# A change to a kernel

A Trainium2 kernel in Tile. Each change is traced through the code before it is run; then its result is given, and at the end why.

## The inputs

From the reference program:

~~~python
kernel_name = 'mk_adj_resnorm_d4_adj_512_239d31'
~~~

The reference program's inputs, by name, type and shape:

~~~text
x: float32 [3327, 512]
adj: int32 [3327, 3327]
L0_gnn_W: float32 [8, 512, 64]
L0_gnn_a1: float32 [8, 64]
L0_gnn_a2: float32 [8, 64]
L1_gnn_W_self: float32 [512, 512]
L1_gnn_b_self: float32 [512]
L1_gnn_W_nb: float32 [512, 512]
L1_gnn_b_nb: float32 [512]
L1_gnn_W_comb: float32 [1024, 512]
L1_gnn_b_comb: float32 [512]
L2_gnn_W_nb: float32 [512, 512]
L2_gnn_b_nb: float32 [512]
L2_gnn_W_line: float32 [512, 512]
L2_gnn_b_line: float32 [512]
L3_gnn_W: float32 [4, 128, 128]
L3_gnn_a: float32 [4, 256]
~~~

## The kernel

This version passes the check below. Parts that the changes do not touch are left out, as marked.

~~~python
from contextlib import ExitStack
import concourse.bass as bass
import concourse.tile as tile
from concourse import mybir
from concourse.masks import make_identity
# ... lines 6 to 11 stand in the diff
U32 = mybir.dt.uint32
I16 = mybir.dt.int16
AF = mybir.ActivationFunctionType
ALU = mybir.AluOpType
AX = mybir.AxisListType
PSUM = bass.MemoryType.PSUM
DRAM = bass.MemoryType.DRAM
P = 128
BIG = 1e30
EPS = 1e-5
GAT_ALPHA = 0.2
SAGE_ALPHA = 0.01
KEEP = 64.0
@with_exitstack
def general_path(
    ctx: ExitStack,
    tc: tile.TileContext,
    x: bass.AP,
    adj: bass.AP,
    l0_w: bass.AP,
    l0_a1: bass.AP,
    l0_a2: bass.AP,
    l1_w_self: bass.AP,
    l1_b_self: bass.AP,
# ... lines 36 to 46 left out
):
    nc = tc.nc
    N, D = x.shape
    NB = (N + P - 1) // P
    NP = NB * P
# ... lines 52 to 55 left out
    const = ctx.enter_context(tc.tile_pool(name="const", bufs=1))
    dram = ctx.enter_context(tc.tile_pool(name="dram", bufs=1, space=DRAM))
# ... lines 58 to 86 left out
    def load_block(t, src, b):
        if src is not x:
# ... lines 89 to 102 left out
    def layernorm_store(fin, y, b, dst):
        st = fin.tile([P, 6], F32, name="st")
        nc.vector.bn_stats(st, y)
        mv = fin.tile([P, 2], F32, name="mv")
        nc.vector.bn_aggr(mv, st)
        rs = fin.tile([P, 1], F32, name="rs")
        nc.gpsimd.tensor_scalar(rs, mv[:, 1:2], EPS, 1.0, ALU.add, ALU.mult)
        nc.gpsimd.tensor_tensor(rs, rs, mhalf, ALU.pow)
        o = fin.tile([P, D], F32, name="o")
        nc.vector.tensor_scalar(o, y, mv[:, 0:1], rs, ALU.subtract, ALU.mult)
        if dst is not out:
# ... lines 114 to 117 left out
    def columns_to_rows(ps, pool, dst, cols, n):
        for c0 in range(0, n, P):
            k = min(P, n - c0)
            pt = ps.tile([P, P], F32, name="pt_rows", tag="tr")
            nc.tensor.transpose(pt[:k, :], cols[:, c0:c0 + k], ident)
            sb = pool.tile([P, P], F32, name="sb_rows")
            nc.vector.tensor_copy(sb[:k, :], pt[:k, :])
            nc.sync.dma_start(dst[c0:c0 + k, :], sb[:k, :])
    def gat(lname, src, dst, H, OUT, load_weights, first):
        FUSED = OUT < P
        M = OUT + 1 if FUSED else OUT
        HM = H * M
        with ExitStack() as lay:
            keep = lay.enter_context(tc.tile_pool(name=lname + "keep", bufs=1))
# ... lines 132 to 137 left out
            if first:
# ... lines 139 to 142 left out
            with tc.tile_pool(name=lname + "pw", bufs=1) as wp, \
                    tc.tile_pool(name=lname + "px", bufs=3) as xp, \
                    tc.tile_pool(name=lname + "pp", bufs=2, space=PSUM) as ps:
# ... lines 146 to 152 left out
                for b in range(NB):
# ... lines 154 to 167 left out
                    if first:
                        wb = xp.tile([P, H, M], F32, name="wb")
                        nc.vector.tensor_copy(wb[:, :, :OUT], pw)
                        if FUSED:
                            nc.gpsimd.memset(wb[:, :, OUT:M], 1.0)
# ... lines 173 to 177 left out
            with ExitStack() as pa:
                one = pa.enter_context(tc.tile_pool(name=lname + "a1", bufs=1))
                two = pa.enter_context(tc.tile_pool(name=lname + "a2", bufs=2))
# ... lines 181 to 184 left out
                for b in range(NB):
                    ab = two.tile([P, NP], I32, name="ab")
                    load_adj(ab, b)
                    mneg = one.tile([P, NP], BF16, name="mneg", bufs=1 if first else 2)
                    if first:
# ... lines 190 to 194 left out
                        near = one.tile([P, NP], BF16, name="near")
                        nc.vector.tensor_scalar(near, cum, KEEP, 2.0, ALU.is_le, ALU.add)
                        code = two.tile([P, NP], BF16, name="code")
                        nc.vector.tensor_mul(code, near, m)
# ... lines 199 to 215 left out
            with tc.tile_pool(name=lname + "s", bufs=2) as sp, \
                    tc.tile_pool(name=lname + "sp", bufs=2, space=PSUM) as ps:
# ... lines 218 to 222 left out
                columns_to_rows(ps, sp, uv_d, uv.rearrange("p h s b -> p (h s b)"), H * 2 * NB)
                if first:
                    cols = sp.tile([P, 3, NB], F32, name="cols")
                    nc.vector.tensor_scalar(cols[:, 0, :], deg, 0.0, None, ALU.is_equal)
# ... lines 227 to 230 left out
                    columns_to_rows(ps, sp, rows_d, cols.rearrange("p s b -> p (s b)"), 3 * NB)
            with ExitStack() as pm:
                one = pm.enter_context(tc.tile_pool(name=lname + "m1", bufs=1))
                two = pm.enter_context(tc.tile_pool(name=lname + "m2", bufs=2))
                tp = pm.enter_context(tc.tile_pool(name=lname + "mt", bufs=4))
                fin = pm.enter_context(tc.tile_pool(name=lname + "mf", bufs=2))
                if first:
# ... lines 238 to 242 left out
                with tc.tile_pool(name=lname + "cp", bufs=1, space=PSUM) as ps:
# ... lines 244 to 251 left out
                G = 512 // M
                for b0, nb in chunks(7):
                    W = nb * P
# ... lines 255 to 260 left out
                    for h in range(H):
# ... lines 262 to 268 left out
                        for j in range(NB):
# ... lines 270 to 276 left out
                            nc.scalar.activation(tw, tw, AF.Exp)
                            for s in range(2):
                                nc.tensor.matmul(acc[:M, s, :hw], wh[:, j, h * M:(h + 1) * M],
# ... lines 280 to 284 left out
                        for s in range(2):
                            nc.tensor.matmul(acc[:M, s, :hw], colsum[:, h * M:(h + 1) * M],
                                             empty[:, s * hw:(s + 1) * hw], start=False, stop=True)
                        ot = two.tile([P, 7 * P], F32, name="ot")
                        nc.scalar.copy(ot[:M, :W].rearrange("p (s i) -> p s i", s=2), acc[:M, :, :hw])
# ... lines 290 to 300 left out
                        for q0 in range(0, nb, G):
                            n = min(G, nb - q0)
                            pt = ps.tile([P, G, M], F32, name="pt", tag="tr")
                            for q in range(n):
                                nc.tensor.transpose(pt[:, q, :], ot[:M, (q0 + q) * P:(q0 + q + 1) * P],
                                                    ident[:M, :M])
                            if FUSED:
                                nc.vector.reciprocal(rden[:, q0:q0 + n], pt[:, :n, OUT:M])
                            nc.vector.tensor_mul(hb[:, q0:q0 + n, h, :], pt[:, :n, :OUT],
                                                 rden[:, q0:q0 + n].to_broadcast([P, n, OUT]))
                    for q in range(nb):
# ... lines 312 to 316 left out
                        nc.scalar.activation(e, e, AF.Exp)
# ... lines 318 to 321 left out
    def aggregate(lname, src, dst, edge, rrow, load_weights, dense):
        with ExitStack() as lay:
            one = lay.enter_context(tc.tile_pool(name=lname + "1", bufs=1))
            two = lay.enter_context(tc.tile_pool(name=lname + "2", bufs=2))
            three = lay.enter_context(tc.tile_pool(name=lname + "3", bufs=3))
            fin = lay.enter_context(tc.tile_pool(name=lname + "f", bufs=2))
            pa = lay.enter_context(tc.tile_pool(name=lname + "pa", bufs=1, space=PSUM))
            ps = lay.enter_context(tc.tile_pool(name=lname + "ps", bufs=2, space=PSUM))
# ... lines 330 to 333 left out
            for b0, nb in chunks(4):
                W = nb * P
# ... lines 336 to 347 left out
                at = two.tile([P, DC, 4 * P], F32, name="at")
                for c in range(DC):
                    nc.vector.tensor_mul(at[:, c, :W], acc[:, c, :W], rr[:, :W])
# ... lines 351 to 356 left out
                dense(one, fin, ps, weights, b0, nb, at, xt, xr, dst)
# ... lines 358 to 367 left out
    def l0_weights(wp, xp):
        H, _, OUT = l0_w.shape
# ... lines 370 to 393 left out
    def l1_dense(one, fin, ps, weights, b0, nb, at, xt, xr, dst):
        ws, wn, wc, bc, bs = weights
        W = nb * P
        comb = one.tile([P, 2 * DC, 4 * P], F32, name="comb")
        for s, (w, v) in enumerate(((ws, xt), (wn, at))):
# ... lines 399 to 424 left out
    def l2_dense(one, fin, ps, weights, b0, nb, at, xt, xr, dst):
        wn, wl, bn, bl = weights
        for q in range(nb):
            z = []
            for name, w, bias, v in (("xj", wn, bn, at), ("xi", wl, bl, xt)):
# ... lines 430 to 436 left out
                z.append(zz)
# ... lines 438 to 442 left out
    def l3_weights(wp, xp):
        H, K, OUT = l3_w.shape
        Q = OUT // 4
        raw = wp.tile([P, H, 4, Q], F32, name="raw")
        nc.sync.dma_start(raw.rearrange("p h s q -> p h (s q)"), l3_w.rearrange("h p o -> p h o"))
        neg = wp.tile([P, H, 4, Q], F32, name="neg")
        nc.vector.tensor_scalar(neg, raw, -1.0, None, ALU.mult)
        w = wp.tile([P, DC, H, OUT], F32, name="w")
        r, i, j, k = range(4)
        table = (((raw, r), (raw, i), (raw, j), (raw, k)),
                 ((neg, i), (raw, r), (raw, k), (neg, j)),
                 ((neg, j), (neg, k), (raw, r), (raw, i)),
                 ((neg, k), (raw, j), (neg, i), (raw, r)))
        for c in range(4):
            for s in range(4):
                part, at = table[c][s]
                nc.vector.tensor_copy(w[:, c, :, s * Q:(s + 1) * Q], part[:, :, at, :])
        a = wp.tile([P, 2, H, OUT], F32, name="a")
        for s in range(2):
            nc.sync.dma_start(a[:, s], bass.AP(tensor=l3_a.tensor, offset=l3_a.offset + s * OUT,
                                               ap=[[0, P], [2 * OUT, H], [1, OUT]]))
        return w, a
    gat("l3", xs_d[2], out, l3_w.shape[0], l3_w.shape[2], l3_weights, False)
HEAVY = ((0, 9, 14, 120, 9, 3), (9, 18, 14, 120, 9, 3), (18, 27, 14, 120, 9, 3))
CAPS = (0, 19, 15, 13, 11, 10, 10, 9, 9, 8, 8, 7, 7, 7, 7, 7, 6, 6, 6, 6, 6, 6, 6, 6, 5, 5)
SLOTS = (0, 48, 40, 40, 32, 32, 32, 32, 32) + (24,) * 17
SEGMENTS = (0, 16, 12, 10, 9, 8, 8, 8, 7, 7, 7, 7, 7, 6, 6, 6, 6, 6, 6, 6, 6, 6, 6, 6, 6, 6)
# ... lines 470 to 475 stand in the diff
        self.cuts, self.L, self.K, self.rounds, self.at = cuts, L, K, rounds, at
        self.idx = pool.tile([P, L], U32, name=f"idx{name}")
        self.dst = pool.tile([P, L], BF16, name=f"dst{name}")
        self.near = None
        self.nmid = pool.tile([P, 1], F32, name=f"nmid{name}")
class Banks:
    def __init__(self, rest, **pools):
# ... lines 483 to 488 stand in the diff
    def add(self, stages):
        self.live.append(stages)
    def step(self):
        for stages in list(self.live):
            if next(stages, self) is self:
                self.live.remove(stages)
    def drain(self, between=lambda: None):
        while self.live:
            self.step()
            between()
@with_exitstack
def sparse_path(ctx, tc, flag_i, x, adj, l0_w, l0_a1, l0_a2, l1_w_self, l1_b_self, l1_w_nb, l1_b_nb,
                l1_w_comb, l1_b_comb, l2_w_nb, l2_b_nb, l2_w_line, l2_b_line, l3_w, l3_a, out):
    nc = tc.nc
    N, D = x.shape
    NB = (N + P - 1) // P
    NP = NB * P
    LAST = N - (NB - 1) * P
    DC = D // P
    HW = NP // 2
    assert LAST == P - 1 and NB % 2 == 0
    def row(src, n, rows=P):
        return bass.AP(tensor=src.tensor, offset=src.offset, ap=[[0, rows], [1, n]])
    def pool_in(lay, name, bufs=1, **kw):
        return lay.enter_context(tc.tile_pool(name=name, bufs=bufs, reuse_waits="tile", **kw))
    const = pool_in(ctx, "s_const")
    dram = ctx.enter_context(tc.tile_pool(name="s_dram", bufs=1, space=DRAM))
    keep = pool_in(ctx, "s_keep")
    lists = []
    for b in range(NB):
        parts = HEAVY if b == 0 else ((0, SEGMENTS[b], CAPS[b], SLOTS[b], SEGMENTS[b], 1),)
        total = parts[-1][1]
        lists.append([])
        for q, (s0, s1, L, K, n, rounds) in enumerate(parts):
            cuts = [int(NP * ((s0 + (s1 - s0) * s / n) / total) ** 2) // 2 * 2 for s in range(n + 1)]
            cuts = [c for i, c in enumerate(cuts) if i in (0, n) or c >= 8 * rounds]
            lists[b].append(EdgeList(keep, f"{b}_{q}", cuts, L, K, rounds, sum(map(len, lists)) - 0))
    for l in lists[0]:
        l.near = keep.tile([P, l.L], BF16, name="near" + l.idx.name)
    NL = sum(map(len, lists))
# ... lines 529 to 531 left out
    first = [sum(chunks_of[1:b]) for b in range(NB + 1)]
    cnt = keep.tile([P, NL], F32, name="cnt")
    dgs = keep.tile([P, NL], F32, name="dgs")
# ... lines 535 to 540 left out
    def iota(name, n, dtype, step, base, mult, pool=const):
        t = pool.tile([P, n], dtype, name=name)
# ... lines 543 to 555 left out
    before = const.tile([P, P], F32, name="before")
# ... lines 557 to 567 left out
    H0, _, OUT0 = l0_w.shape
    H3, _, OUT3 = l3_w.shape
    ROWS = N + 2
    t0_d = dram.tile([ROWS, H0 * (OUT0 + 2)], F32, name="t0_d")
    t1_d = dram.tile([ROWS, 3 * D], BF16, name="t1_d")
    x1_d = dram.tile([NP, D], F32, name="x1_d")
    z1_d = dram.tile([NP, D], F32, name="z1_d")
    t2_d = dram.tile([ROWS, 3 * D], BF16, name="t2_d")
    t3_d = dram.tile([ROWS, H3 * (OUT3 + 2)], F32, name="t3_d")
# ... lines 577 to 585 left out
            nc.sync.dma_start(t[p0:p1], src_d[b * P + p0:b * P + p1, :])
    def transposed(pool, ps, src, xsum=None, b=0):
        pt = ps.tile([P, DC, P], F32, name="pt", tag="tr")
        for c in range(DC):
            nc.tensor.transpose(pt[:, c, :], src[:, c * P:(c + 1) * P], ident)
        xt = pool.tile([P, DC, P], F32, name="xt")
        if xsum is None:
            nc.scalar.copy(xt, pt)
            return xt
        n = LAST if b == NB - 1 else P
        for c in range(DC):
            nc.scalar.activation(xt[:, c, :n], pt[:, c, :n], AF.Identity, accum_out=xsum[:, c, b:b + 1])
        if n < P:
            nc.scalar.copy(xt[:, :, n:], pt[:, :, n:])
        return xt
    def times(ps, xt, w):
        po = ps.tile([P, D], F32, name="po")
        for c in range(DC):
            nc.tensor.matmul(po, xt[:, c, :], w[:, c], start=c == 0, stop=c == DC - 1)
        return po
    def moments(fin, y):
        st = fin.tile([P, 6], F32, name="st")
        nc.vector.bn_stats(st, y)
        mv = fin.tile([P, 2], F32, name="mv")
# ... lines 610 to 618 stand in the diff
        nc.scalar.copy(t3[:, 0], src)
        yield
        nc.vector.tensor_sub(t, src, t3[:, 0])
        yield
        nc.scalar.copy(t3[:, 1], t)
        yield
        nc.vector.tensor_sub(t3[:, 2], t, t3[:, 1])
    def scaled(o, y, mv, rs):
        nc.vector.tensor_scalar(o, y, mv[:, 0:1], rs, ALU.subtract, ALU.mult)
    def structure(big, mid, ps):
        abs_ = [[big.tile([P, HW], I32, name=f"ab{k}{s}") for s in range(2)] for k in range(1)]
        for ab in abs_:
            nc.gpsimd.memset(ab[1][:, HW - 1:], 0)
        def fetch(b):
            ab = abs_[b % len(abs_)]
            for s in range(2):
                w = min(HW, N - s * HW)
                if b == NB - 1:
                    nc.gpsimd.memset(ab[s][96:P, :], 0)
                for p0, p1 in rows_of(b):
                    nc.sync.dma_start(ab[s][p0:p1, :w], adj[b * P + p0:b * P + p1, s * HW:s * HW + w])
            return ab
        def masks(b, ab):
            ms = []
            for s in range(2):
                m = big.tile([P, HW], BF16, name="m", bufs=2)
                nc.scalar.activation(m, ab[s], AF.Sign, accum_out=half[:, s, b:b + 1])
                ms.append(m)
# ... lines 647 to 649 left out
        for b in range(NB):
# ... lines 651 to 655 left out
            if many:
                nc.vector.tensor_add(deg[:, b:b + 1], half[:, 0, b:b + 1], half[:, 1, b:b + 1])
                lone = mid.tile([P, 1], F32, name="lone")
                nc.vector.tensor_scalar(lone, deg[:, b:b + 1], 0.0, None, ALU.is_equal)
            seen = None
            for q, l in enumerate(lists[b]):
                L, K, cuts, rounds, a = l.L, l.K, l.cuts, l.rounds, l.at
                E = 1 if l.near is None else 2
                dg = dgs[:, a:a + 1]
# ... lines 665 to 669 left out
                for s in range(len(cuts) - 1):
# ... lines 671 to 676 left out
                    if s == (len(cuts) - 1) // 2:
                        if q == 0 and ab is not None:
# ... lines 679 to 704 left out
                if l.near is not None:
                    upto = mid.tile([P, 1], F32, name="upto", bufs=2)
                    if seen is None:
# ... lines 708 to 717 left out
                W = K + E + 1
                G = min(SPAN, 512 // W)
                for c0 in range(0, L, G):
                    g = min(G, L - c0)
                    u = mid.tile([P, g * P], BF16, name="u")
                    nc.vector.tensor_scalar(u, place[:, c0 * P:(c0 + g) * P], start, None, ALU.is_ge)
# ... lines 724 to 733 left out
                    off = mid.tile([P, g, 1], I16, name="off")
                    nc.vector.tensor_sub(off[:, :, 0], pos[:, c0:c0 + g], v[:, :, 1])
                    eq = mid.tile([P, g, K], I16, name="eq")
                    nc.vector.tensor_tensor(eq, slot[:, None, :K].to_broadcast([P, g, K]),
                                            off.to_broadcast([P, g, K]), ALU.is_equal)
                    nc.vector.tensor_mul(eq, eq, v[:, :, 1 + E:])
                    with nc.allow_low_precision(reason="whole numbers below 4096"):
                        nc.vector.tensor_reduce(l.idx[:, c0:c0 + g], eq, AX.X, ALU.add)
                    nc.vector.scalar_tensor_tensor(l.dst[:, c0:c0 + g], l.idx[:, c0:c0 + g], 0.0, v[:, :, 0],
                                                   ALU.is_gt, ALU.mult)
                    if l.near is not None:
                        nc.vector.tensor_sub(off[:, :, 0], pos[:, c0:c0 + g], v[:, :, 2])
                        nc.vector.scalar_tensor_tensor(l.near[:, c0:c0 + g], off[:, :, 0], -KEEP,
                                                       l.dst[:, c0:c0 + g], ALU.is_ge, ALU.mult)
            yield b
    def groups():
        for b in range(NB):
            at = 0
            for l in lists[b]:
                n = -(-l.L // GROUP)
                c0 = 0
                for k in range(n):
                    g = l.L // n + (k < l.L % n)
# ... lines 757 to 764 stand in the diff
                in_offset=bass.IndirectOffsetOnAxis(ap=l.idx[:, c0 + c:c0 + c + 1], axis=0))
        return t
# ... lines 767 to 775 stand in the diff
            self.table, self.H, self.OUT, self.w, self.wa, self.k = table, H, OUT, w, wa, k
            self.M = OUT + 2
            self.fall = keep.tile([P, 3 * H, NB], F32, name=name + "fall")
            self.own = keep.tile([P, 3, 2 * H, NB], BF16, name=name + "own")
            self.xsum = keep.tile([P, DC, NB], F32, name=name + "xsum")
        def products(self, ps, xt):
            pw = times(ps, xt, self.w)
            pf = ps.tile([P, 2 * self.H], F32, name="pf")
            for c in range(DC):
                nc.tensor.matmul(pf, xt[:, c, :], self.wa[:, c, :], start=c == 0, stop=c == DC - 1)
            return pw, pf
        def write(self, b, pool, pw, pf):
            H, OUT = self.H, self.OUT
            tb = pool.tile([P, H, self.M], F32, name="tg")
            nc.scalar.copy(tb[:, :, :OUT], pw.rearrange("p (h o) -> p h o", h=H))
            nc.vector.tensor_copy(self.fall[:, :2 * H, b], pf)
            nc.vector.tensor_copy(tb[:, :, OUT], pf[:, H:])
            nc.vector.tensor_scalar(tb[:, :, OUT + 1], pf[:, H:], GAT_ALPHA, None, ALU.mult)
            nc.vector.tensor_scalar(self.fall[:, 2 * H:, b], pf[:, H:], -1.0, None, ALU.mult)
            store(self.table, b, tb.rearrange("p h m -> p (h m)"), 2)
        def finish(self, pool, ps):
            H, OUT = self.H, self.OUT
            mean = pool.tile([1, H, self.M], F32, name="mean")
# ... lines 799 to 811 left out
            nc.vector.tensor_scalar(dg, ident[:2 * H, :2 * H], mc, None, ALU.mult)
            pb = ps.tile([P, 512], F32, name="pb", tag="tr")
            nc.tensor.matmul(pb[:, :2 * H], ones[:2 * H, :], dg, start=True, stop=True)
            bc = pool.tile([P, 2 * H], F32, name="bc")
            nc.vector.tensor_copy(bc, pb[:, :2 * H])
            nc.vector.tensor_copy(mean[:, :, OUT], bc[0:1, :H])
            nc.vector.tensor_scalar(mean[:, :, OUT + 1], bc[0:1, :H], GAT_ALPHA, None, ALU.mult)
            for r in range(2):
                nc.sync.dma_start(self.table[r:r + 1, :], mean.rearrange("p h m -> p (h m)"))
            f1 = self.fall[:, :H, :]
            sh = pool.tile([P, H, NB], F32, name="sh")
            nc.vector.tensor_tensor(sh, f1, bc[:, :H, None].to_broadcast([P, H, NB]), ALU.add)
            nc.vector.scalar_tensor_tensor(sh, sh, GAT_ALPHA, sh, ALU.mult, ALU.max)
            u = self.fall[:, H:2 * H, :]
            v = self.fall[:, 2 * H:, :]
            nc.vector.tensor_sub(u, f1, sh)
            nc.vector.scalar_tensor_tensor(v, f1, GAT_ALPHA, sh, ALU.mult, ALU.subtract)
            for _ in pieces(self.own, self.fall[:, H:, :]):
                pass
            sp = pool.tile([P, H], F32, name="sp")
            nc.vector.tensor_add(sp, bc[:, :H], bc[:, H:])
            mxs = pool.tile([P, 1], F32, name="mxs")
            nc.vector.tensor_reduce(mxs, sp, AX.X, ALU.max)
# ... lines 835 to 878 stand in the diff
            H, OUT = self.H, self.OUT
            hh = H // 2
            rden = fin.tile([P, 2, hh, 1], F32, name="rden")
            h = fin.tile([P, 2, hh, OUT], F32, name="h")
            for s in range(2):
                nc.vector.tensor_scalar(rden[:, s], acc[s][:, :, OUT:OUT + 1], 1e-30, None, ALU.max)
            nc.vector.reciprocal(rden, rden)
            for s in range(2):
                nc.vector.tensor_mul(h[:, s], acc[s][:, :, :OUT], rden[:, s].to_broadcast([P, hh, OUT]))
            hq = h.rearrange("p s h o -> p (s h o)")
            e = fin.tile([P, D], F32, name="e")
            nc.scalar.activation(e, hq, AF.Exp)
            yield
# ... lines 892 to 900 stand in the diff
            for s in range(2):
                pr = tmp.tile([P, H, OUT], F32, name="pr")
                nc.vector.tensor_mul(pr, w[:, c], a[:, s])
                nc.vector.tensor_reduce(wa[:, c, s * H:(s + 1) * H], pr, AX.X, ALU.add)
    wpool = pool_in(ctx, "s_w")
    w3 = wpool.tile([P, DC, H3, OUT3], F32, name="w3")
    wa3 = wpool.tile([P, DC, 2 * H3], F32, name="wa3")
    bias1 = wpool.tile([P, D], F32, name="bias1")
    zero = wpool.tile([1, 3 * D], BF16, name="zero")
    nc.gpsimd.memset(zero, 0.0)
    for r in range(2):
        nc.sync.dma_start(t1_d[r:r + 1, :], zero)
        nc.sync.dma_start(t2_d[r:r + 1, :], zero)
    lay = ExitStack()
    wlay = pool_in(lay, "l1w")
    wx = wlay.tile([P, DC, D], F32, name="wx")
    wn = wlay.tile([P, DC, D], F32, name="wn1")
    big = pool_in(lay, "l0big")
    code = iota("code", NP, U16, 1, 2, 0, big)
    mid = pool_in(lay, "l0mid")
    work = Stages()
    with ExitStack() as pro:
        wp = pool_in(pro, "l0pw")
        xp = pool_in(pro, "l0px", 2)
        ps2 = pool_in(pro, "l0pp2", 2, space=PSUM)
        ps1 = pool_in(pro, "l0pp1", 1, space=PSUM)
# ... lines 927 to 929 left out
        w0 = wp.tile([P, DC, H0, OUT0], F32, name="w0")
        for c in range(DC):
            nc.sync.dma_start(w0[:, c], l0_w[:, c * P:(c + 1) * P, :].rearrange("h p o -> p h o"))
        a0 = wp.tile([P, 2, H0, OUT0], F32, name="a0")
        for s, src in enumerate((l0_a1, l0_a2)):
            nc.sync.dma_start(a0[:, s].rearrange("p h o -> p (h o)"), row(src, H0 * OUT0))
        wa0 = wp.tile([P, DC, 2 * H0], F32, name="wa0")
        g0 = Gat("g0", t0_d, H0, OUT0, w0, wa0, 0)
        next(made)
        score_weights(wa0, xp, w0, a0, H0, OUT0)
# ... lines 940 to 948 left out
        def fused_weights():
# ... lines 950 to 966 left out
            pb = ps.tile([P, D], F32, name="po")
            for k in range(2 * DC):
                bb = wp.tile([P, P], F32, name="bb", bufs=2)
                nc.vector.tensor_copy(bb, bs[:, k].to_broadcast([P, P]))
                nc.tensor.matmul(pb, bb, wc[:, k, :], start=k == 0, stop=k == 2 * DC - 1)
            nc.vector.tensor_add(bias1, pb, bc)
        ready, whole = -1, True
        def more(n=1):
            nonlocal ready, whole
            for k in range(n):
                b = next(made, None)
                whole = b is not None or ready == NB - 1
                ready = ready if b is None else b
        fused = Stages()
        for t in range(NB):
            work.add(projection(t))
            work.step()
            more(2)
            if t == 4:
                fused.add(fused_weights())
            fused.step()
        work.drain(more)
        fused.drain(more)
# ... lines 990 to 996 stand in the diff
    banks.rest, banks.pools = ps, {}
    accs, xin = {}, {}
    def layer0(b, acc):
        work.add(layer0_end(b, acc))
    def layer0_end(b, acc):
        yield
        e, mv, rs = yield from g0.summed(fin, acc, xin.pop(b))
        x1 = fin.tile([P, D], F32, name="x1", bufs=2)
        scaled(x1, e, mv, rs)
        store(x1_d, b, x1)
        xt = transposed(fin, ps, x1)
        yield
        tb = fin.tile([P, D], F32, name="tb", bufs=2)
        t3 = fin.tile([P, 3, D], BF16, name="t3", bufs=2)
        for _ in pieces(t3, tb, times(ps, xt, wn)):
            pass
        store(t1_d, b, t3.rearrange("p s d -> p (s d)"), 2)
        yield
        zb = fin.tile([P, D], F32, name="tb", bufs=2)
        nc.scalar.copy(zb, times(ps, xt, wx))
        store(z1_d, b, zb)
    for item in groups():
        b, at = item[0], item[4]
        while ready < b:
            more()
        if at == 0:
            xin[b] = fin.tile([P, D], F32, name="xb", bufs=3)
            load(xin[b], x, b)
        work.add(g0.group(item, pools, accs, layer0))
        more()
        work.step()
        more()
    assert ready == NB - 1
    work.drain()
    lay.close()
    ctx.enter_context(tc.manual_schedule())
    xpool = pool_in(ctx, "s_x")
    xres = [xpool.tile([P, D], F32, name=f"xres{b}") for b in range(NB)]
    nc.vector.tensor_add(deg, half[:, 0, :], half[:, 1, :])
    nc.vector.tensor_scalar(rdeg, deg, 1.0, None, ALU.max)
# ... lines 1037 to 1045 stand in the diff
        if at == 0:
            accs[b] = pacc.tile([P, D], F32, name="acc")
        for c in range(g):
# ... lines 1049 to 1054 stand in the diff
        wp = pool_in(lay, "l2w")
        wn2 = wp.tile([P, DC, D], F32, name="wn2")
        wl2 = wp.tile([P, DC, D], F32, name="wl2")
        bn = wp.tile([P, D], F32, name="bn")
# ... lines 1059 to 1065 stand in the diff
        late = []
        def transposed_weights():
            for src, o in ((l2_w_nb, wn2), (l2_w_line, wl2)):
                for k in range(DC):
                    raw = fin.tile([P, D], F32, name="raw")
                    nc.sync.dma_start(raw, src[k * P:(k + 1) * P, :])
                    yield
                    pt = ps.tile([P, DC, P], F32, name="pt", tag="tr")
                    for c in range(DC):
                        nc.tensor.transpose(pt[:, c, :], raw[:, c * P:(c + 1) * P], ident)
                    nc.scalar.copy(o[:, :, k * P:(k + 1) * P], pt)
        def score_parts():
            Q = OUT3 // 4
            raw3 = wp.tile([P, H3, 4, Q], F32, name="raw3")
            nc.sync.dma_start(raw3.rearrange("p h s q -> p h (s q)"), l3_w.rearrange("h p o -> p h o"))
            a3 = wp.tile([P, 2, H3, OUT3], F32, name="a3")
            for s in range(2):
                nc.sync.dma_start(a3[:, s], bass.AP(tensor=l3_a.tensor, offset=l3_a.offset + s * OUT3,
                                                    ap=[[0, P], [2 * OUT3, H3], [1, OUT3]]))
            yield
            neg3 = wp.tile([P, H3, 4, Q], F32, name="neg3")
            nc.vector.tensor_scalar(neg3, raw3, -1.0, None, ALU.mult)
            r, i, j, k = range(4)
            signs = (((raw3, r), (raw3, i), (raw3, j), (raw3, k)),
                     ((neg3, i), (raw3, r), (raw3, k), (neg3, j)),
                     ((neg3, j), (neg3, k), (raw3, r), (raw3, i)),
                     ((neg3, k), (raw3, j), (neg3, i), (raw3, r)))
            for c in range(4):
                yield
                for s in range(4):
                    part, at = signs[c][s]
                    nc.vector.tensor_copy(w3[:, c, :, s * Q:(s + 1) * Q], part[:, :, at, :])
            yield
            score_weights(wa3, wp, w3, a3, H3, OUT3)
        def layer1(b, acc):
            work.add(layer1_end(b, acc))
        def layer1_end(b, acc):
            yield
            zb = xin.pop(b)
            y = fin.tile([P, D], F32, name="e")
            nc.vector.scalar_tensor_tensor(y, acc, rdeg[:, b:b + 1], zb, ALU.mult, ALU.add)
# ... lines 1107 to 1115 stand in the diff
            xt = transposed(xts, ps, x2)
            yield
            po = times(ps, xt, wn2)
            yield
            tb = fin.tile([P, D], F32, name="tb")
            nc.vector.tensor_add(tb, po, bn)
            t3 = fin.tile([P, 3, D], BF16, name="t3")
            own = own_part(b, xt)
            if b < NB - LATE:
                work.add(own)
            else:
                late.append(own)
            yield from pieces(t3, tb)
            store(t2_d, b, t3.rearrange("p s d -> p (s d)"), 2)
        def own_part(b, xt):
            yield
            po = times(ps, xt, wl2)
            yield
            xi = fin.tile([P, D], F32, name="xi")
            nc.vector.tensor_add(xi, po, bl)
            nc.vector.scalar_tensor_tensor(xi, xi, SAGE_ALPHA, xi, ALU.mult, ALU.max)
            nc.vector.tensor_add(xres[b], xi, xres[b])
        prep = transposed_weights()
        for k in range(2 * DC + 1):
            next(prep, None)
        work.add(score_parts())
        for item in groups():
            b, at = item[0], item[4]
            if at == 0:
# ... lines 1145 to 1151 stand in the diff
            if late and len(late) + len(work.live) < LATE + 2:
                work.add(late.pop(0))
# ... lines 1154 to 1162 stand in the diff
        ps = Banks(ps1, po=ps2)
        g3 = Gat("g3", t3_d, H3, OUT3, w3, wa3, 1)
        def layer2(b, acc):
            work.add(layer2_end(b, acc))
        def layer2_end(b, acc):
            yield
            y = fin.tile([P, D], F32, name="e")
            nc.scalar.mul(y, acc, rnear if b == 0 else rdeg[:, b:b + 1])
            yield
# ... lines 1172 to 1180 stand in the diff
            yield
            pw, pf = g3.products(ps, xt)
# ... lines 1183 to 1194 stand in the diff
            work.add(layer3_end(b, acc))
        def layer3_end(b, acc):
            yield
            e, mv, rs = yield from g3.summed(fin, acc, xres[b])
            o = fin.tile([P, D], F32, name="o")
            nm = fin.tile([P, 1], F32, name="nm")
            nc.vector.scalar_tensor_tensor(nm, mv[:, 0:1], -1.0, rs, ALU.mult, ALU.mult)
            nc.scalar.activation(o, e, AF.Identity, bias=nm, scale=rs)
            store(out, b, o)
        def verdict():
            yield
            bad = fin.tile([P, 2, NL], F32, name="bad")
            nc.vector.memset(bad, 0.0)
            n0 = len(HEAVY)
            found = fin.tile([P, NB], F32, name="found")
            nc.vector.tensor_copy(found[:, 1:], cnt[:, n0:])
            nc.vector.tensor_reduce(found[:, 0:1], cnt[:, :n0], AX.X, ALU.add)
            nc.vector.tensor_tensor(bad[:, 0, :NB], deg, found, ALU.not_equal)
            nc.vector.tensor_add(bad[:, 1, :], starts, dgs)
            room = fin.tile([P, NL], F32, name="room")
            for ls in lists:
                for l in ls:
                    nc.gpsimd.memset(room[:, l.at:l.at + 1], float(l.L * P))
# ... lines 1218 to 1224 left out
            pt = pools[3].tile([P, GROUP, 2, H3], F32, name="pe")
            nc.tensor.matmul(pt[0:1, 0, 0, 0:1], tot[:, 0:1], ones[:, 0:1], start=True, stop=True)
            nc.vector.tensor_copy(flag_i, pt[0:1, 0, 0, 0:1])
        work.add(verdict())
        for item in groups():
            work.add(g3.group(item, pools, accs, layer3, sall))
            work.step()
        work.drain()
@with_exitstack
def kernel_body(ctx: ExitStack, tc: tile.TileContext, *args):
    nc = tc.nc
    pool = ctx.enter_context(tc.tile_pool(name="flagp", bufs=1))
# ... lines 1237 to 1245 left out
def kernel(**inputs):
# ... lines 1247 to 1249 left out
    from concourse import mybir as _mybir
    from concourse.bass_utils import run_bass_kernel_spmd as _run
    nc = _bacc.Bacc("TRN2", target_bir_lowering=False, num_devices=1)
    arrays, args = {}, []
    for name in _INS:
        a = _np.ascontiguousarray(inputs[name])
        arrays[f"in_{name}_dram"] = a
        args.append(nc.dram_tensor(f"in_{name}_dram", a.shape, _mybir.dt.from_np(a.dtype), kind="ExternalInput").ap())
    for i, (shape, dtype) in enumerate(_OUTS):
        dt = _mybir.dt.from_np(_np.dtype(dtype))
        args.append(nc.dram_tensor(f"out_{i}_dram", shape, dt, kind="ExternalOutput").ap())
# ... lines 1261 to 1265 left out
~~~

## The check

Each version is built for the chip and then run in the instruction-level simulator with its race detector on. The run must end, and the outputs must be finite and agree with the reference within bounds. A version can fail by a data race, a semaphore race, a deadlock, NaN or inf, wrong values, a read of memory that it has not written, or a refusal by the build. The simulator fills memory that was never written with NaN and refuses most reads of bytes that still belong to an earlier tile. Tile gives a tile its slot at its first write; tiles of one tag take their slots in the order in which the code first writes them, while other ready work may be reordered; a deadlock over slots is found when the kernel is built.

## Change 1, to the kernel above

~~~diff
--- before.py
+++ after.py
@@ -6,6 +6,7 @@
 from concourse._compat import with_exitstack
 F32 = mybir.dt.float32
 BF16 = mybir.dt.bfloat16
+FP8 = mybir.dt.float8e4
 I32 = mybir.dt.int32
 I8 = mybir.dt.int8
 U16 = mybir.dt.uint16
@@ -470,6 +471,7 @@
 GROUP = 4
 SPAN = 10
 LATE = 4
+AHEAD = 2
 RANGE = 60.0
 class EdgeList:
     def __init__(self, pool, name, cuts, L, K, rounds, at):
@@ -483,6 +485,18 @@
         self.rest, self.pools = rest, pools
     def tile(self, *args, **kw):
         return self.pools.get(kw.get("tag", kw["name"]), self.rest).tile(*args, **kw)
+class Ring:
+    def __init__(self, pool, n, width, dtype):
+        self.n, self.at, self.live = n, 0, []
+        self.t = pool.tile([P, n, width], dtype, name="gt")
+    def take(self, g):
+        at = self.at if self.at + g <= self.n else 0
+        self.at = at + g
+        assert all(at + g <= a or a + n <= at for a, n in self.live)
+        self.live.append((at, g))
+        return self.t[:, at:at + g, :]
+    def done(self):
+        self.live.pop(0)
 class Stages:
     def __init__(self):
         self.live = []
@@ -610,9 +624,12 @@
         nc.vector.bn_aggr(mv, st)
         return mv
     def rstd(fin, mv):
+        for _ in range(AHEAD):
+            yield
         rs = fin.tile([P, 1], F32, name="rs")
         nc.gpsimd.tensor_scalar(rs, mv[:, 1:2], EPS, 1.0, ALU.add, ALU.mult)
         nc.gpsimd.tensor_tensor(rs, rs, mhalf, ALU.pow)
+        yield
         return rs
     def pieces(t3, t, src=None):
         src = t if src is None else src
@@ -757,8 +774,8 @@
                     yield b, l, c0, g, at
                     c0 += g
                     at += g
-    def gather(pool, table, l, c0, g, width, dtype=F32):
-        t = pool.tile([P, GROUP, width], dtype, name="gt")
+    def gather(ring, table, l, c0, g):
+        t = ring.take(g)
         for c in range(g):
             nc.gpsimd.indirect_dma_start(
                 out=t[:, c, :], out_offset=None, in_=table[:, :],
@@ -767,9 +784,10 @@
     def kept(sall, b, at, g):
         return None if sall is None or b == 0 else sall[:, first[b] + at:first[b] + at + g, :]
     def select(pool, which, c0, g, dtype=F32, s=None):
+        kw = {} if s is None else dict(saturate=False)
         s = pool.tile([P, GROUP, P], dtype, name="sel") if s is None else s
         nc.vector.tensor_tensor(s[:, :g, :], lane1[:, None, :].to_broadcast([P, g, P]),
-                                which[:, c0:c0 + g, None].to_broadcast([P, g, P]), ALU.is_equal)
+                                which[:, c0:c0 + g, None].to_broadcast([P, g, P]), ALU.is_equal, **kw)
         return s
     class Gat:
         def __init__(self, name, table, H, OUT, w, wa, k):
@@ -835,44 +853,47 @@
             nc.vector.tensor_scalar(spread[:, self.k:self.k + 1], mxs, RANGE, None, ALU.is_gt)
         def group(self, item, pools, accs, done, sall=None):
             b, l, c0, g, at = item
-            gp, sp, pacc, pone = pools
+            ring, sp, pacc, pone = pools
             H, OUT, M = self.H, self.OUT, self.M
             hh = H // 2
-            G = gather(gp, self.table, l, c0, g, H * M)
+            G = gather(ring, self.table, l, c0, g)
             far = sp.tile([P, GROUP * P], I16, name="far")
             nc.scalar.activation(far[:, :g * P], place[:, c0 * P:(c0 + g) * P], AF.Abs, bias=l.nmid, scale=2.0)
             yield
             have = kept(sall, b, at, g)
+            ds = sp.tile([P, GROUP * P], BF16, name="ds")
+            nc.vector.tensor_scalar(ds[:, :g * P], far[:, :g * P], dgs[:, l.at:l.at + 1], None, ALU.is_lt)
+            yield
+            pe = pone.tile([P, GROUP, 2, H], F32, name="pe")
+            for c in range(g):
+                for k in range(3):
+                    nc.tensor.matmul(pe[:, c], ds[:, c * P:(c + 1) * P], self.own[:, k, :, b],
+                                     start=k == 0, stop=k == 2)
+            yield
+            sc = sp.tile([P, GROUP, 2, H], F32, name="sc")
+            Gh = G.rearrange("p c (h m) -> p c h m", m=M)
+            nc.vector.tensor_tensor(sc[:, :g], pe[:, :g], Gh[:, :, :, OUT:].rearrange("p c h s -> p c s h"), ALU.add)
+            nc.vector.tensor_tensor(sc[:, :g, 0], sc[:, :g, 0], sc[:, :g, 1], ALU.max)
+            w = pone.tile([P, GROUP, H], F32, name="w")
+            nc.scalar.activation(w[:, :g], sc[:, :g, 0], AF.Exp)
+            nc.scalar.activation(Gh[:, :, :, OUT], sc[:, :g, 0], AF.Exp)
             if have is None:
                 S = select(sp, l.dst, c0, g)
             else:
                 S = sp.tile([P, GROUP, P], F32, name="sel")
                 nc.scalar.copy(S[:, :g], have)
-            ds = sp.tile([P, GROUP * P], BF16, name="ds")
-            nc.vector.tensor_scalar(ds[:, :g * P], far[:, :g * P], dgs[:, l.at:l.at + 1], None, ALU.is_lt)
-            pe = pone.tile([P, GROUP, 2, H], F32, name="pe")
-            for c in range(g):
-                for k in range(3):
-                    nc.tensor.matmul(pe[:, c], ds[:, c * P:(c + 1) * P], self.own[:, k, :, b],
-                                     start=k == 0, stop=k == 2)
-            yield
-            sc = sp.tile([P, GROUP, 2, H], F32, name="sc")
-            Gh = G[:, :g, :].rearrange("p c (h m) -> p c h m", m=M)
-            nc.vector.tensor_tensor(sc[:, :g], pe[:, :g], Gh[:, :, :, OUT:].rearrange("p c h s -> p c s h"), ALU.add)
-            nc.vector.tensor_tensor(sc[:, :g, 0], sc[:, :g, 0], sc[:, :g, 1], ALU.max)
-            w = pone.tile([P, GROUP, H], F32, name="w")
-            nc.scalar.activation(w[:, :g], sc[:, :g, 0], AF.Exp)
-            nc.scalar.activation(Gh[:, :, :, OUT], sc[:, :g, 0], AF.Exp)
-            yield
-            Gc = G[:, :g, :].rearrange("p c (h m) -> p (c h) m", m=M)
+            yield
+            Gc = G.rearrange("p c (h m) -> p (c h) m", m=M)
             nc.vector.tensor_mul(Gc[:, :, :OUT], Gc[:, :, :OUT],
                                  w[:, :g].rearrange("p c (h o) -> p (c h) o", o=1).to_broadcast([P, g * H, OUT]))
+            yield
             if at == 0:
                 accs[b] = [pacc.tile([P, hh, M], F32, name="acc") for s in range(2)]
             for c in range(g):
                 for s in range(2):
                     nc.tensor.matmul(accs[b][s], S[:, c, :], G[:, c, s * hh * M:(s + 1) * hh * M],
                                      start=at + c == 0, stop=at + c == chunks_of[b] - 1)
+            ring.done()
             if at + g == chunks_of[b]:
                 done(b, accs.pop(b))
         def summed(self, fin, acc, xb):
@@ -892,9 +913,7 @@
             nc.vector.scalar_tensor_tensor(hq, hq, 0.0, xb, ALU.max, ALU.add)
             nc.vector.scalar_tensor_tensor(e, e, 1.0, hq, ALU.min, ALU.add)
             mv = moments(fin, e)
-            yield
-            rs = rstd(fin, mv)
-            yield
+            rs = yield from rstd(fin, mv)
             return e, mv, rs
     def score_weights(wa, tmp, w, a, H, OUT):
         for c in range(DC):
@@ -990,7 +1009,7 @@
         g0.finish(xp, ps)
         while not whole:
             more()
-    pools = (pool_in(lay, "l0g", 5), pool_in(lay, "l0s", 2),
+    pools = (Ring(pool_in(lay, "l0g"), 28, H0 * (OUT0 + 2), F32), pool_in(lay, "l0s", 2),
              pool_in(lay, "l0pa", 4, space=PSUM), pool_in(lay, "l0p1", 1, space=PSUM))
     fin = pool_in(lay, "l0f")
     ps = pools[3]
@@ -1037,9 +1056,9 @@
     nc.vector.tensor_scalar(rnear, rdeg[:, 0:1], KEEP, None, ALU.min)
     nc.vector.reciprocal(rdeg, rdeg)
     nc.vector.reciprocal(rnear, rnear)
-    def mean_group(item, table, near, gp, sp, pacc, accs, done, sall=None):
+    def mean_group(item, table, near, ring, sp, pacc, accs, done, sall=None):
         b, l, c0, g, at = item
-        G = gather(gp, table, l, c0, g, 3 * D, BF16)
+        G = gather(ring, table, l, c0, g)
         yield
         S = select(sp, l.near if near and l.near is not None else l.dst, c0, g, BF16, kept(sall, b, at, g))
         yield
@@ -1049,6 +1068,7 @@
             for k in range(3):
                 nc.tensor.matmul(accs[b], S[:, c, :], G[:, c, k * D:(k + 1) * D],
                                  start=at + c + k == 0, stop=k == 2 and at + c == chunks_of[b] - 1)
+        ring.done()
         if at + g == chunks_of[b]:
             done(b, accs.pop(b))
     with ExitStack() as lay:
@@ -1059,7 +1079,7 @@
         nc.sync.dma_start(bn, row(l2_b_nb, D))
         bl = wp.tile([P, D], F32, name="bl")
         nc.sync.dma_start(bl, row(l2_b_line, D))
-        gp, sp = pool_in(lay, "l1g", 4), pool_in(lay, "l1s", 3)
+        ring, sp = Ring(pool_in(lay, "l1g"), 16, 3 * D, BF16), pool_in(lay, "l1s", 3)
         fin = pool_in(lay, "l1f", 2)
         pacc, ps = pool_in(lay, "l1pa", 2, space=PSUM), pool_in(lay, "l1ps", 2, space=PSUM)
         xts = pool_in(lay, "l1xt", LATE + 2)
@@ -1107,9 +1127,7 @@
             nc.vector.tensor_add(y, y, bias1)
             nc.vector.scalar_tensor_tensor(y, y, 0.0, xres[b], ALU.max, ALU.add)
             mv = moments(fin, y)
-            yield
-            rs = rstd(fin, mv)
-            yield
+            rs = yield from rstd(fin, mv)
             x2 = xres[b]
             scaled(x2, y, mv, rs)
             yield
@@ -1145,7 +1163,7 @@
                 load(xres[b], x1_d, b)
                 xin[b] = fin.tile([P, D], F32, name="zb", bufs=3)
                 load(xin[b], z1_d, b)
-            work.add(mean_group(item, t1_d, False, gp, sp, pacc, accs, layer1))
+            work.add(mean_group(item, t1_d, False, ring, sp, pacc, accs, layer1))
             work.step()
         while work.live:
             work.step()
@@ -1154,9 +1172,9 @@
         for own in late:
             work.add(own)
         work.drain()
-    sall = pool_in(ctx, "s_all").tile([P, first[NB], P], BF16, name="sall")
+    sall = pool_in(ctx, "s_all").tile([P, first[NB], P], FP8, name="sall")
     with ExitStack() as lay:
-        gp, sp = pool_in(lay, "l2g", 4), pool_in(lay, "l2s", 3)
+        ring, sp = Ring(pool_in(lay, "l2g"), 20, 3 * D, BF16), pool_in(lay, "l2s", 3)
         fin = pool_in(lay, "l2f", 2)
         pacc, ps2 = pool_in(lay, "l2pa", 2, space=PSUM), pool_in(lay, "l2p2", 2, space=PSUM)
         ps1 = pool_in(lay, "l2p1", 1, space=PSUM)
@@ -1172,9 +1190,7 @@
             nc.vector.scalar_tensor_tensor(y, y, SAGE_ALPHA, y, ALU.mult, ALU.max)
             nc.vector.tensor_add(y, y, xres[b])
             mv = moments(fin, y)
-            yield
-            rs = rstd(fin, mv)
-            yield
+            rs = yield from rstd(fin, mv)
             scaled(xres[b], y, mv, rs)
             yield
             xt = transposed(fin, ps, xres[b], g3.xsum, b)
@@ -1183,12 +1199,12 @@
             yield
             g3.write(b, fin, pw, pf)
         for item in groups():
-            work.add(mean_group(item, t2_d, True, gp, sp, pacc, accs, layer2, sall))
+            work.add(mean_group(item, t2_d, True, ring, sp, pacc, accs, layer2, sall))
             work.step()
         work.drain()
         g3.finish(fin, ps)
     with ExitStack() as lay:
-        pools = (pool_in(lay, "l3g", 5), pool_in(lay, "l3s", 3),
+        pools = (Ring(pool_in(lay, "l3g"), 28, H3 * (OUT3 + 2), F32), pool_in(lay, "l3s", 3),
                  pool_in(lay, "l3pa", 4, space=PSUM), pool_in(lay, "l3p1", 2, space=PSUM))
         fin = pool_in(lay, "l3f", 2)
         def layer3(b, acc):
~~~

### Trace

1. The hunks in order.
- `FP8 = mybir.dt.float8e4` and `AHEAD = 2`: new names.
- `class Ring`: one SBUF tile `gt` of n rows with a FIFO list `live`.
- `rstd` becomes a generator with two leading yields and one trailing yield.
- `gather` takes its rows from a ring.
- `select` passes `saturate=False` when it writes into `sall`.
- `Gat.group` is cut into six stages, and `S` is made later.
- `summed`, `layer1_end` and `layer2_end` use `yield from rstd`.
- Rings replace the `gt` pools: 28, 16, 20 and 28 rows.
- `mean_group` uses the ring and calls `ring.done()`.
- `sall` goes from BF16 to FP8.

2. Sizes. `CAPS` has 26 entries, so NB = 26. `table` in `l3_weights` indexes c up to 4, so DC = 4, D = 512. With GROUP = 4, L = 19 gives groups 4,4,4,4,3; L = 7 gives 4,3; L = 6 gives 3,3; L = 5 gives 3,2. No block has fewer than two groups, so late blocks end two steps apart.

3. Does the ring assert ever fire in layers 0 and 3? One group is added per `work.step()`. `step` walks the live list oldest first. The stages are: 0 gather and `far`; 1 `ds`; 2 `pe`; 3 `sc`, `w`, the second Exp, `S`; 4 the multiply; 5 the matmuls and `ring.done()`. At step i+5 group i calls `done()` before group i+5 calls `take`. Four older groups of at most 4 rows remain (16), the new one needs 4, and a wrap wastes at most 3 rows: 23, against 28. The assert holds at the first wrap and at every later one.

4. The ring in layers 1 and 2. `mean_group` takes at stage 0 and calls `done()` at stage 2, so one older group is live at a take: 4 + 4 + 3 = 11, within 16 and 20. Every group has the same number of yields, so `live.pop(0)` removes the finishing group's own entry.

5. Does a gather overwrite rows still being read? `take` hands out rows only after the old group's matmuls were emitted, so the write follows the last read in code order. All of it is one tile's access history, where Tile draws the WAR edge. Rows read are exactly rows gathered: `G` is now the slice of g rows, and `for c in range(g)` writes each whole row. Nothing unwritten is read.

6. Slots inside `group`, with `sp` of 2 bufs in layer 0 and `pone` of 1. `far` is written at step i, read at i+1. `ds` is written at i+1, read at i+2, before group i+2 writes its own. `pe` is written at i+2, read at i+3 by group i, which steps ahead of group i+1's `pe` write. `w` is written at i+3, read at i+4, ahead of group i+1's write. `S` is written at i+3, read at i+5; group i+2 writes its `sel` at i+5, after group i in list order. Two bufs suffice. Layer 3 has 3 and 2, which is more.

7. Order of values inside `group`. `sc` reads `Gh[..., OUT:]`, then Exp overwrites `Gh[..., OUT]`, then the multiply scales the columns `:OUT` and the matmul reads all columns. Moving `S` changes no operand. `w` lies in PSUM; ScalarE writes it and VectorE reads it as the one PSUM input of `tensor_mul`. The Trainium skill's PSUM page allows one PSUM tensor input per VectorE instruction, and `G` is SBUF.

8. `rstd` as a generator. A caller left on the plain call would get a generator object as `rs`. The callers are `summed`, `layer1_end`, `layer2_end`; each now has `rs = yield from rstd(fin, mv)`. `layernorm_store` computes its own `rs`. Layers 0 and 3 get it through `summed`.

9. Slots of the longer tails. `manual_schedule` is entered after layer 0, so from there on a slot's last read should precede its reuse in code order. Let a block's last group finish at step s.
- Layer 1: `e` is written at s+2, read by `scaled` at s+5. Block b+2 writes its `e` at s+6. Two bufs hold.
- Layer 2: `y` is written at s+2, moments at s+3, `rs` at s+5, `scaled` at s+6. Block b+2 has s+4, so its `y` is written at s+6: a tie. Block b's generator stands earlier in `live`, so its `scaled` is emitted first. `mv` is written at s+3, and b+2 writes at s+7.
- Layer 3: `e` is written at s+2, last read by `nc.scalar.activation(o, e, ...)` at s+6; block b+2's Exp into `e` is also at s+6 and again after it. The margin is zero, but the order is right.

10. Layer 1's late parts. Could several `own_part` calls ask for `po` together, with 2 bufs? Put s = 0 for block 25. Late entries arrive at steps 2, 4, 6, 8. The condition `len(late) + len(work.live) < LATE + 2` lets them in after steps 3, 5, 6, 8, so their `po` is written at steps 5, 7, 8, 10 and read one step on. The main `po` of blocks 24 and 25 is written at steps 5 and 7. At most two are alive; at step 8 both older ones are read before own 24 writes. `late` is empty when the loop ends. `xts` with 6 bufs: `xt(25)` reuses block 19's, which is not a late one.

11. Layer 0 has `fin` with one buf, and `e` of b+1 comes in code at s+4 while `scaled` of b is at s+6. Is that a deadlock? Here Tile may reorder: `e(b+1)` waits on `scaled(b)`, which needs only block b's `rs`, `mv` and `x1`. Per tag, first writes still run in block order, so the printed tails make no cycle. `xb` with 3 bufs: block b+3's load waits on block b's `hq` line, which needs nothing of b+3. The `tr` and `po` slots shared with `structure` run in one direction, since `structure` is not seen to read a layer 0 result; its PSUM lines are partly left out.

12. FP8 `sall`. Its values are results of `is_equal`, 0 or 1, exact in this format. For b = 0 `kept` returns None, so `S` is BF16 there. Elsewhere the stationary operand is fp8 and the moving one bf16. The Trainium skill says fp8 without DoubleRow runs at bf16 speed; it does not say whether the two may be mixed, though neither is fp32. Layer 3 widens it by `nc.scalar.copy(S[:, :g], have)`. Each slice from `first[b] + at` is written in layer 2 before layer 3 reads it. Whether `tensor_tensor` takes `saturate` is a builder matter, open here.

13. Space. `sall` covers 205 chunks: 52480 bytes become 26240. The layer 2 ring grows from 16 to 20 rows of 3072 bytes, 12288 more, so layer 2 shrinks on balance. Layer 3 gains 8 rows of a little over 2 KiB, less than `sall` frees. Layer 0 gains about 17 KiB without that relief; its total cannot be formed, as `big` and `mid` are partly left out. PSUM in layer 0 is unchanged: 4 banks of `acc`, plus `pe`, `w`, `tr`, `po`.

14. Weighing. No step found a fault. Left open are the fp8 with bf16 matmul, the keyword, and layer 0's space, all of which would be build refusals. The riskiest new access is the reuse of ring rows by a gather, closed by `assert all(at + g <= a or a + n <= at for a, n in self.live)` with `ring.done()` after the matmuls. The forecast is a pass.

Verdict before the run: it passes the check (chance of passing: 81 in 100).

### Result

The version passed the check. It also gave the right result on a Trainium2 chip.

## Why change 1 passed

A near version produced NaN or inf:

~~~text
NonfiniteError: dt.float32@h_3404_set:[[512, 128], [1, 512]]_acted has 2264 nonfinite elements, 3.45458984375%
~~~

From that version to this one (the hunks that bear on the fault; 7 others are left out):

~~~diff
--- before.py
+++ after.py
@@ -487,10 +488,14 @@
 class Ring:
     def __init__(self, pool, n, width, dtype):
-        self.n, self.at = n, 0
+        self.n, self.at, self.live = n, 0, []
         self.t = pool.tile([P, n, width], dtype, name="gt")
     def take(self, g):
         at = self.at if self.at + g <= self.n else 0
         self.at = at + g
+        assert all(at + g <= a or a + n <= at for a, n in self.live)
+        self.live.append((at, g))
         return self.t[:, at:at + g, :]
+    def done(self):
+        self.live.pop(0)
 class Stages:
     def __init__(self):
@@ -886,4 +894,5 @@
                     nc.tensor.matmul(accs[b][s], S[:, c, :], G[:, c, s * hh * M:(s + 1) * hh * M],
                                      start=at + c == 0, stop=at + c == chunks_of[b] - 1)
+            ring.done()
             if at + g == chunks_of[b]:
                 done(b, accs.pop(b))
@@ -1003,5 +1010,5 @@
         while not whole:
             more()
-    pools = (Ring(pool_in(lay, "l0g"), 20, H0 * (OUT0 + 2), F32), pool_in(lay, "l0s", 2),
+    pools = (Ring(pool_in(lay, "l0g"), 28, H0 * (OUT0 + 2), F32), pool_in(lay, "l0s", 2),
              pool_in(lay, "l0pa", 4, space=PSUM), pool_in(lay, "l0p1", 1, space=PSUM))
     fin = pool_in(lay, "l0f")
~~~

The riskiest access is a gather into ring rows whose earlier group still has matmuls to come. In `Gat.group` a group takes rows at stage 0 and calls `ring.done()` at stage 5, so four older groups are live at each take: 16 rows, plus 4 new, plus at most 3 lost at a wrap, 23 within 28. `assert all(at + g <= a or a + n <= at for a, n in self.live)` checks every take while the kernel is built.

The near version had 20 rows in layer 0 and no assert. By hand, with the six stages of `Gat.group` as printed above, block 0 takes 4,4,3,3 three times and its last group sits in rows 3 to 5. The fourth group of block 1 finds row 18, wraps to 0 and takes rows 0 to 3. Row 3 is overwritten after the old group's multiply and before its matmul. Tile keeps overlapping accesses to one tile in code order, so this is no race: the matmul reads a raw row, whose `OUT` column holds a score instead of a weight.

The message names `h`, 128 by 512, at an activation, which fits `nc.scalar.activation(e, hq, AF.Exp)` in `summed`. Likely a non-positive denominator, clamped at `1e-30`, made `h` huge and Exp overflowed; the message names neither layer nor row. The rule comes from the code.

The trace in hindsight. Step 3 decided it: 16 + 4 + 3 = 23 against 28, which recounts correctly, and 23 exceeds the near version's 20. One small slip: step 2 says `table` "indexes c up to 4"; `for c in range(4)` runs 0 to 3, and DC = 4 stands. The step counts of steps 9 and 10 and the 205 chunks recount correctly.

The result settles step 12's doubts, the fp8 stationary operand with a bf16 moving one and the `saturate` keyword, and step 13's layer 0 space. Steps 11 and 13 rested partly on left-out lines, as they said. Step 9's rule for manual scheduling was a guess.

To carry over. When pool slots are replaced by rows of one hand-managed tile, count the rows still live at each take, including those lost at a wrap: Tile orders overlapping accesses to one tile as the code writes them and so keeps a too-early overwrite.
